# A change to a kernel

A Trainium2 kernel in raw Bass. Each change is traced through the code before it is run; then its result is given, and at the end why.

## The inputs

From the reference program:

~~~python
kernel_name = 'mk_adaln_d1_jaxref_r4_5d569c'
~~~

The reference program's inputs, by name, type and shape:

~~~text
L0_attn_x: float32 [4, 2048, 256]
L0_attn_head_dim_mask: int32 [128]
L0_attn_w_q: float32 [256, 128]
L0_attn_w_k: float32 [256, 128]
L0_attn_w_v: float32 [256, 128]
L0_attn_w_o: float32 [128, 256]
L0_ffn_shared_gate: float32 [512, 256]
L0_ffn_shared_up: float32 [512, 256]
L0_ffn_shared_down: float32 [256, 512]
L0_ffn_gate_w: float32 [8, 256, 512]
L0_ffn_up_w: float32 [8, 256, 512]
L0_ffn_down_w: float32 [8, 512, 256]
L0_ffn_router_w: float32 [8, 256]
L0_ffn_routing_bias: float32 [8]
L0_c: float32 [4, 256]
L0_wmod: float32 [256, 1536]
~~~

## The kernel

This version passes the check below. Parts that the changes do not touch are left out, as marked.

~~~python
from contextlib import ExitStack
from itertools import chain
import numpy as np
import concourse.bass as bass
from concourse import mybir
F32 = mybir.dt.float32
F32R = mybir.dt.float32r
BF16 = mybir.dt.bfloat16
I32 = mybir.dt.int32
U32 = mybir.dt.uint32
ALU = mybir.AluOpType
ACT = mybir.ActivationFunctionType
AX_X = mybir.AxisListType.X
P = 128
# ... lines 15 to 17 left out
def product(pe, out, l_hi, l_lo, r_hi, r_lo, first=True, last=True):
# ... lines 19 to 21 left out
def hold(eng, d, semaphore, value):
    eng.wait_ge(semaphore, value)
    eng.sem_inc(d.passed, 1)
def attention_phase(nc, d, x, cT_in, wmod, wqkv, wo, mask, router_w, router_bias):
    NB, S, H = x.shape
    D = P
    HC = H // P
    NT = S // P
    GQ = 256
    NG = S // GQ
    ALL = NB * NG
# ... lines 33 to 37 left out
    with ExitStack() as ctx:
        sb = lambda n, s, t: ctx.enter_context(nc.sbuf_tensor(n, s, t))
        sem = lambda n: ctx.enter_context(nc.semaphore(n))
# ... lines 41 to 43 left out
        y_bank = ctx.enter_context(nc.psum_tensor("y_bank", [P, 512], F32))
        rows, ident = d.mod_rows, d.ident
# ... lines 46 to 108 left out
        x_mm, vt_done, hT_hi_done, hT_lo_done = sem("x_mm"), sem("vt_done"), sem("hT_hi_done"), sem("hT_lo_done")
# ... lines 110 to 115 left out
        y_mm, x1_done = sem("y_mm"), sem("x1_done")
# ... lines 117 to 158 left out
        def _(sp):
            def chunk(m):
# ... lines 161 to 168 left out
            def store_piece(i):
                sp.wait_ge(piece_split, 2 * i + 2)
                o = W * (i % 3)
                for part, src in enumerate((piece_hi[:].bitcast(F32), piece_raw[:])):
                    sp.dma_start(d.w_parts[i // 3, :, part, o:o + W], src).then_inc(piece_out, 16)
# ... lines 174 to 183 left out
            sp.dma_start(d.bias[:], router_bias.to_broadcast([P, d.E])).then_inc(d.router_loaded, 16)
# ... lines 185 to 211 left out
        def _(pool):
            d.set_constants(pool)
            def reciprocal_deviation(m):
                pool.wait_ge(stats_done, 4 * m + 4)
                pool.tensor_scalar(veps[:, m % 3, :], mv[:, m % 3, :, 1], EPS, None, ALU.add).then_inc(rstd_done, 1)
# ... lines 217 to 219 left out
            def normalise(m):
                pool.wait_ge(rstd_done, 2 * m + 2)
                for t in range(2):
                    pool.tensor_scalar(XS[:, m % 3, t, :], XS[:, m % 3, t, :], mv[:, m % 3, t, 0:1],
                                       rstd[:, m % 3, t:t + 1], ALU.subtract, ALU.mult).then_inc(xhat_done, 1)
# ... lines 225 to 229 left out
            def bounded(gate, n):
                pool.tensor_scalar(sign[:], gate, 0.0, 2.0, ALU.is_ge, ALU.mult).then_inc(row_fix, 1)
# ... lines 232 to 234 left out
                pool.tensor_tensor(gate, gate, sign[:], ALU.mult).then_inc(row_fix, 1)
                pool.wait_ge(row_fix, n + 3)
                pool.tensor_scalar(gate, gate, FLOOR, None, ALU.max).then_inc(row_fix, 1)
                pool.wait_ge(row_fix, n + 4)
                pool.tensor_tensor(gate, gate, sign[:], ALU.mult).then_inc(row_fix, 1)
                pool.wait_ge(row_fix, n + 5)
            def output_weights(b):
                if b >= 2:
                    pool.wait_ge(y_mm, NG * (b - 1))
                pool.tensor_tensor(wo_gated[:], wo_masked[:], rows[:, b, 0:H], ALU.mult).then_inc(wo_split, 1)
# ... lines 245 to 258 left out
            pool.tensor_scalar(row_buf[:, 1, 0:H], row_buf[:, 1, 0:H], 1.0, None, ALU.add).then_inc(row_fix, 1)
# ... lines 260 to 289 left out
        def _(act):
            def turned(m):
# ... lines 292 to 294 left out
                for c in range(HC):
                    act.activation(vt[:, m % 2, GQ * c:GQ * c + GQ], x_home(m)[:, GQ * c:GQ * c + GQ], ACT.Identity,
                                   scale=mod_cols[:, 1, c, m // NG:m // NG + 1],
                                   bias=mod_cols[:, 0, c, m // NG:m // NG + 1]).then_inc(vt_done, 1)
            def rows_high(m):
                act.wait_ge(vt_done, 2 * m + 2)
# ... lines 301 to 382 left out
        def _(pe):
            def turn_rows(m):
                if m > NG:
                    pe.wait_ge(vq_lo_done, 2 * m)
                elif m >= 2:
                    pe.wait_ge(vt_done, 2 * m - 2)
# ... lines 389 to 452 left out
            def scores(G, c, h):
                b = G // NG
                if c == 0 and h == 0:
                    pe.wait_ge(k_lo_done, NG * (b + 1))
                    pe.wait_ge(vq_lo_done, 2 * G + 2)
                if G == 0 and c == 0 and h == 1:
                    pe.wait_ge(vq_lo_done, 2 * NG)
                for j in range(2):
                    o = PAIR * h + 512 * j
                    mm = product(pe, s_pair[h][:, 512 * j:512 * j + 512],
                                 qT_hi[:, G % QS, P * c:P * c + P], qT_lo[:, G % QS, P * c:P * c + P],
                                 kT_hi[b % 2][:, o:o + 512], kT_lo[b % 2][:, o:o + 512])
                    mm.then_inc(s_mm, 1)
# ... lines 466 to 490 left out
            def project(G):
# ... lines 492 to 494 left out
                if has_m(G + 1 + NG + 1):
                    pe.wait_ge(vt_done, 2 * (G + 1 + NG + 2))
# ... lines 497 to 501 left out
                mm.then_inc(y_mm, 1)
# ... lines 503 to 537 left out
        def _(dve):
# ... lines 539 to 545 left out
            def normalise(m):
                dve.wait_ge(rstd_done, 2 * m + 2)
                for t in range(2):
                    dve.tensor_scalar(XS[:, m % 3, t, :], XS[:, m % 3, t, :], mv[:, m % 3, t, 0:1],
                                      rstd[:, m % 3, t:t + 1], ALU.subtract, ALU.mult).then_inc(xhat_done, 1)
# ... lines 551 to 559 left out
            def values_queries_low(m):
# ... lines 561 to 565 left out
                dve.scalar_tensor_tensor(out=lo, in0=vq_home(m)[:, GQ:2 * GQ], scalar=SCALE, in1=hi.bitcast(F32),
                                         op0=ALU.mult, op1=ALU.subtract).then_inc(vq_lo_done, 1)
            statistics(0)
            dve.wait_ge(silu_c, 1)
            dve.tensor_scalar(ce[:], ce[:], 1.0, None, ALU.add).then_inc(silu_c, 1)
# ... lines 571 to 573 left out
            dve.tensor_tensor(cT[:], cT[:], ce[:], ALU.mult).then_inc(silu_c, 1)
# ... lines 575 to 579 left out
            dve.tensor_scalar(mod_cols[:, 1], cols[:, 1], 1.0, None, ALU.add).then_inc(mod_fix, 1)
# ... lines 581 to 591 left out
            dve.tensor_scalar(wo_masked[:], wo_raw, mask_f[:], None, ALU.mult).then_inc(w_split, 1)
# ... lines 593 to 619 left out
            def denominators(G):
                dve.wait_ge(exp_done, 4 * G + 4)
                dve.tensor_reduce(den[:, G % 2, :], esum[:, G % 2, :, :], AX_X, ALU.add).then_inc(den_done, 1)
# ... lines 623 to 627 left out
            def residual(G):
                dve.wait_ge(y_mm, G + 1)
                dve.wait_ge(den_done, 2 * G + 2)
                dve.wait_ge(xr_in[G % 3], 16 * (G // 3 + 1))
                for c in range(2):
                    tile = XR[:, G % 3, c, :]
                    dve.scalar_tensor_tensor(out=tile, in0=y_bank[:, H * c:H * c + H],
                                             scalar=rden[:, G % 2, c:c + 1], in1=tile,
                                             op0=ALU.mult, op1=ALU.add).then_inc(x1_done, 1)
# ... lines 637 to 689 left out
def inside(n, count):
    return not isinstance(n, int) or 0 <= n < count
def gated_blocks(ctx, nc, d, tag, count, H, I):
    HC, IC = H // P, I // P
# ... lines 694 to 696 left out
    sem = lambda n: ctx.enter_context(nc.semaphore(f"{tag}_{n}"))
    f.bank = [ctx.enter_context(nc.psum_tensor(f"{tag}_bank{i}", [P, 512], F32)) for i in range(8)]
    g_bank, u_bank, a_bank, x_bank = f.bank[0:4]
    f.y_bank = f.bank[4:6]
# ... lines 701 to 707 left out
    f.y_mm, f.y_out = sem("y_mm"), sem("y_out")
    of_rows = lambda columns: x_bank[:, 0:P * columns].rearrange("p (c t) -> p c t", t=P)
    def pair_rows(t, k):
        return t[:, k // 2 % 2, :, k % 2, :]
    def both_rows(t, k):
        first = k // 2 % 2
        return t[:, first:3:2 - first, :, k % 2, :]
    def block_rows(t, par):
# ... lines 716 to 724 stand in the diff
        mm.then_inc(f.xT_mm, 1)
    def pe_turn_products(pe, m, j, par):
        pe.wait_ge(f.prod_done, m + 1)
        if inside(m - 1, count):
# ... lines 729 to 739 left out
    def pe_pair_gate_up(pe, m, k, weights, up_free, value, beside=iter(())):
# ... lines 741 to 744 left out
        for out, hi, lo, done in ((g_bank, *weights[0], f.gate_mm), (up_home(k), *weights[1], f.up_mm)):
            if done is f.up_mm and value > 0:
                pe.wait_ge(up_free, value)
            for i in range(HALF_IC):
                o = P * (HALF_IC * (k % 2) + i)
                for c in range(HC):
                    x_hi, x_lo = flat(xT_hi, c), flat(xT_lo, c)
                    w_hi, w_lo = hi(c)[:, o:o + P], lo(c)[:, o:o + P]
                    for n, (w, x) in enumerate(((w_hi, x_hi), (w_hi, x_lo), (w_lo, x_hi))):
# ... lines 754 to 757 left out
                        small = next(beside, None)
                        if small:
                            small()
    def pe_down(pe, m, par, weights, free, value):
        pe.wait_ge(f.aT_lo_done, m + 1)
        pe.wait_ge(free, value)
# ... lines 764 to 767 left out
        mm.then_inc(f.y_mm, 1)
    def pe_pair_down(pe, m, k, third, weights, parts=(0, 1)):
# ... lines 770 to 777 left out
        if parts[-1] == 1:
            mm.then_inc(f.y_mm, 1)
# ... lines 780 to 807 left out
    def dve_pair_products_low(dve, m, at):
        dve.wait_ge(f.aT_hi_done, m + 1)
        dve.tensor_tensor(aT_lo[:, at, :], prod[:], aT_hi[:, at, :].bitcast(F32),
                          ALU.subtract).then_inc(f.aT_lo_done, 1)
    def dve_products(dve, m, up):
# ... lines 813 to 816 left out
        dve.tensor_tensor(prod[:], silu_g[:], up[:, 0:I], ALU.mult).then_inc(f.prod_done, 1)
    f.pair_rows, f.up_home, f.u_bank = pair_rows, up_home, u_bank
    f.pe_turn_rows, f.pe_turn_products, f.pe_gate_up, f.pe_down = pe_turn_rows, pe_turn_products, pe_gate_up, pe_down
# ... lines 820 to 823 left out
    f.dve_products_low, f.dve_pair_products_low = dve_products_low, dve_pair_products_low
    return f
def join_statistics(dve, d, b):
# ... lines 827 to 831 left out
    dve.tensor_tensor(both, mean(0), mean(1), ALU.add).then_inc(d.moments, 1)
    dve.tensor_tensor(squares, second(0), second(1), ALU.add).then_inc(d.moments, 1)
    dve.wait_ge(d.moments, 5 * b + 3)
    dve.scalar_tensor_tensor(out=gap, in0=gap, scalar=(d.row - 4) / 4.0, in1=gap,
                             op0=ALU.mult, op1=ALU.mult).then_inc(d.moments, 1)
    dve.wait_ge(d.moments, 5 * b + 4)
    dve.tensor_tensor(squares, squares, gap, ALU.add).then_inc(d.moments, 1)
def deviations(pool, d, b):
    tb = slice(d.TB * b, d.TB * b + d.TB)
    pool.wait_ge(d.moments, 5 * b + 5)
    pool.tensor_scalar(d.mean_gap[:, tb], d.squares[:, tb], 1.0 / (d.row - 4), EPS, ALU.mult, ALU.add
# ... lines 843 to 845 left out
def offsets(dve, d, first, last):
    tb = slice(d.TB * first, d.TB * last + d.TB)
    dve.wait_ge(d.rstd_done, 2 * last + 2)
    dve.scalar_tensor_tensor(out=d.offset[:, tb], in0=d.mean_sum[:, tb], scalar=-0.5, in1=d.rstd[:, tb],
                             op0=ALU.mult, op1=ALU.mult).then_inc(d.offset_done, 1)
def keep_busy(pe, d, out, n):
    for _ in range(n):
        pe.matmul(out[:, 0:4 * P].rearrange("p (k n) -> p k n", k=4), d.before[:],
                  d.ones[:].unsqueeze(1).to_broadcast([P, 4, P]), start=True, stop=True)
def columns_of(parts, lo_at, o, n):
    return lambda c: parts[:, o + n * c:o + n * c + n], lambda c: parts[:, lo_at + o + n * c:lo_at + o + n * c + n]
def ffn_phase(nc, d, out):
    E, I, W, ROW = d.E, d.I, d.piece, d.row
    H = ROW - 4
    HC, IC = H // P, I // P
    NB, NT, TB = d.NB, d.NT, d.TB
    T = P * NT
    STEPS = d.steps
    ALL = STEPS + d.extra
    B = d.blocks
    NBLK = B - 1
    L0 = ALL + NBLK
    LATE = NT - ALL
    GROUPS = len(d.groups)
    GS = STEPS // GROUPS
# ... lines 871 to 877 stand in the diff
    with ExitStack() as ctx:
        sb = lambda n, s, t: ctx.enter_context(nc.sbuf_tensor(n, s, t))
        sem = lambda n: ctx.enter_context(nc.semaphore(n))
        f = gated_blocks(ctx, nc, d, "f", L0 + LATE, H, I)
# ... lines 882 to 885 left out
        SLOT = 2 * GS * ROW
        in_slot = lambda ap: ap.rearrange("p (s t h) -> p s t h", s=2, t=GS)
        of_two = lambda ap: ap.rearrange("p (a n) -> p a n", a=2)
        more = sb("more_rows", [P, 2 * SLOT], F32)
        h_rows = [in_slot(part[:, SLOT * i:SLOT * i + SLOT]) for part in (spare, more) for i in range(2)]
# ... lines 891 to 897 left out
        assert o + 6 * H <= 2 * SLOT
        rstd, offset = d.rstd, d.offset
        ride = sb("ride", [P, 2, 4], F32)
        is_first = sb("is_first", [P, 2], F32)
        score = sb("score", [P, 2], F32)
        goes_to = sb("goes_to", [P, 2, 1], I32)
        slots = d.w_all[:, 0, 0:SLOTS * C * H].bitcast(F32).rearrange("p (r t h) -> p r t h", r=SLOTS, t=C)
        three = lambda n, t=F32: sb(n, [P, GS, 2, E], t)
# ... lines 906 to 909 left out
        best1, code1, best2, code2, total, gap, place2 = (
            sb(n, [P, GS, 2], F32) for n in ("best1", "code1", "best2", "code2", "total", "gap", "place2"))
        base = sb("base", [P, GROUPS + 1, E], F32)
        place_i = sb("place_i", [P, 2, NT], I32)
        count = sb("count", [P, E], F32)
# ... lines 915 to 919 left out
        PLAN_GROUP = GROUPS - 3
# ... lines 921 to 930 left out
        single_done, vt_done = sem("single_done"), sem("f_vt_done")
        gy_done, biased_done = sem("gy_done"), sem("biased_done")
        logit_mm, logit_done, prob_done = sem("logit_mm"), sem("logit_done"), sem("prob_done")
        route, rank_mm, placed = sem("route"), sem("rank_mm"), sem("placed")
        sent = [sem(f"sent{i}") for i in range(RING)]
        free_known, padded, plan = sem("free_known"), sem("padded"), sem("plan")
        h_in = [sem("h_in0"), sem("h_in1")]
# ... lines 938 to 944 stand in the diff
        SCORED = CHOSEN + 6
        ROUTE = SCORED + 6
        PLAN = 20 + E - 1
# ... lines 948 to 954 stand in the diff
        def steps(eng, step):
            for j in range(4):
                step(j, j % 2)
            with eng.Fori(2, NBLK // 2 - 1) as i:
# ... lines 959 to 962 left out
        def both_halves(m, o):
            b = m // TB
            return rows[:, b:b + NB // 2 + 1:NB // 2, o:o + H]
        def rows_at(m):
            return h_rows[m // GS % RING][:, :, m % GS, 0:H]
        def local(m):
            return m if m < ALL else m - L0
        def third(m):
            return m % 3 if m < ALL else (m - L0 + 2) % 3
        def step_of(s):
            return STEPS + s if s < d.extra else L0 + s - d.extra
        def single_norm(s):
            return early_norm[:, s % 2, :] if s < d.extra else late_norm[:, s % 2, :]
        def single_vt(s):
            return early_vt[:, s % 2, :] if s < d.extra else late_vt[:, s % 2, :]
        def shared_count(m):
            return m + 1 if m < ALL else ALL + m - L0 + 1
# ... lines 980 to 982 left out
        def _(sp):
            sp.dma_start(rows[:, :, 0:H], d.mod_d.rearrange("o (b n) -> o b n", b=NB)[:, :, 3 * H:4 * H]
                         .to_broadcast([P, NB, H])).then_inc(gate_loaded, 16)
# ... lines 986 to 989 left out
            for semaphore, value in d.x1_stored:
                sp.wait_ge(semaphore, value)
            for b in range(NB):
                if b not in d.first_half:
                    d.load_rows(sp, b)
            sp.wait_ge(d.s_const, d.n_tables)
            sp.dma_start(d.x_rows[d.spare_row:d.spare_row + P * E, :].rearrange("(e p) h -> p e h", p=P),
# ... lines 997 to 1002 stand in the diff
                sp.dma_start(d.x_rows[ds(row, P), :], d.pad[:]).then_inc(padded, 16)
            for b in range(NB):
                sp.wait_ge(x_loaded[b], 16)
            sp.wait_ge(gate_loaded, 80)
            sp.wait_ge(plan, PLAN)
            sp.wait_ge(f.xT_mm, ALL)
            sp.wait_ge(gy_done, ALL)
            for i in range(2):
                sp.wait_ge(sent[i], ONCE * (GROUPS // RING))
            sp.wait_ge(d.w_ready, 16)
            for e in range(1, E):
                if e >= 2:
                    end = sp.value_load(d.ends_i[0:1, e - 2:e - 1], min_val=0, max_val=NBLK)
                    hold(sp, d, f.y_mm, end + ALL)
                for k in range(PIECES):
                    part, o = k % 2, PIECE * (k // 2)
                    sp.dma_start(d.w_all[:, e % 2, 3 * W * part + o:3 * W * part + o + PIECE].bitcast(F32),
# ... lines 1020 to 1041 stand in the diff
            deviations(pool, d, NB - 1)
            for g, (first, size) in enumerate(d.groups):
                pool.wait_ge(rows_ready, first + size)
                pool.wait_ge(placed, 2 * g + 2)
                for i in range(size):
                    for part in range(2):
                        n = STEPS * part + first + i
                        for k in range(2):
                            pool.indirect_dma_start(
                                d.x_rows, bass.IndirectOffsetOnAxis(ap=place_i[:, k, n:n + 1], axis=0),
                                h_rows[g % RING][:, part, i, :], None).then_inc(sent[g % RING], 16)
            pool.wait_ge(padded, 16 * (E + 1))
            pool.wait_ge(plan, PLAN)
            for i in range(RING):
                pool.wait_ge(sent[i], ONCE * (GROUPS // RING))
            def load(j, par):
                row = pool.value_load(d.table[0:1, 0, at(j)], min_val=0, max_val=d.all_rows - P)
                pool.dma_start(h[:, par, :], d.x_rows[ds(row, P), :]).then_inc(h_in[par], 16)
            def scatter(j, par):
                if inside(j - 1, NBLK):
# ... lines 1062 to 1068 stand in the diff
                    hold(pool, d, f.xT_mm, j + ALL + 1)
                    load(j + 2, par)
                if inside(j - 2, NBLK):
# ... lines 1072 to 1084 stand in the diff
                if m % TB == 0:
                    act.wait_ge(offset_done, m // TB + 1)
                    for k in (m // TB, m // TB + NB // 2):
                        act.wait_ge(x_loaded[k], 16)
                g = m // GS
                if m % GS == 0 and g >= RING:
                    act.wait_ge(sent[g % RING], ONCE * (g // RING))
                for part in range(2):
                    n = m + STEPS * part
                    act.activation(rows_at(m)[:, part, :], Z[:, d.home(n), :], ACT.Identity, scale=rstd[:, n:n + 1],
                                   bias=offset[:, n:n + 1]).then_inc(norm_done, 1)
            def normalise_single(s):
                if s >= 2:
                    act.wait_ge(f.xT_mm, step_of(s - 2) + 1)
                n = STEPS + s
                act.activation(single_norm(s), Z[:, d.home(n), :], ACT.Identity, scale=rstd[:, n:n + 1],
                               bias=offset[:, n:n + 1]).then_inc(single_done, 1)
            def single_high(s):
                m = step_of(s)
                b = (STEPS + s) // TB
# ... lines 1105 to 1109 left out
                for c in range(HC):
                    act.activation(single_vt(s)[:, P * c:P * c + P], x_bank[:, P * c:P * c + P], ACT.Identity,
                                   scale=d.mod_cols[:, 1, c, b:b + 1], bias=d.mod_cols[:, 0, c, b:b + 1]
                                   ).then_inc(vt_done, 1)
                act.wait_ge(vt_done, HC * s + HC)
# ... lines 1115 to 1121 left out
            for n in range(ALL):
                if n + 3 < STEPS:
                    normalise(n + 3)
                elif n + 3 < ALL:
# ... lines 1126 to 1136 left out
                if n < STEPS and n % GS == GS - 2:
                    act.wait_ge(logit_done, n // GS + 1)
                    act.activation(probs[:], logits[:], ACT.Sigmoid).then_inc(prob_done, 1)
            def output(j, par):
                act.wait_ge(f.y_mm, j + ALL + 1)
                act.wait_ge(told, 3 * j + 3)
# ... lines 1143 to 1161 left out
            for i in range(LATE):
# ... lines 1163 to 1170 left out
                else:
                    f.act_pair_products_high(act, m - 1, third(m - 1))
                if i + 2 < LATE:
                    single_high(s + 2)
                f.act_silu(act, m)
            f.act_pair_products_high(act, L0 + LATE - 1, third(L0 + LATE - 1))
        @block.tensor
        def _(pe):
            def router(n):
                def small(part, c, low):
                    x = (f.xT_lo if low else f.xT_hi)[:, 2 if part else n // 2 % 2, c, n % 2, :]
                    o = 4 * E * (n % GS) + 2 * E * part
# ... lines 1183 to 1186 left out
                    if part == 1 and c == HC - 1:
                        mm.then_inc(logit_mm, 1)
                order = [(0, False)] + [(c, True) for c in range(HC)] + [(c, False) for c in range(1, HC)]
                return iter([lambda part=part, c=c, low=low: small(part, c, low)
                             for part in range(2) for c, low in order])
# ... lines 1192 to 1203 left out
                mm.then_inc(rank_mm, 1)
            def turn(m):
                if m < STEPS:
                    ap = rows_at(m)
                    f.pe_turn_rows(pe, m, 2 * HC, lambda c: ap[:, c // HC, P * (c % HC):P * (c % HC) + P],
# ... lines 1209 to 1215 stand in the diff
            def down_block(j, par, weights):
                if inside(j - 2, NBLK):
                    f.pe_down(pe, j + ALL, par, weights, y_copied, j - 1)
                else:
                    f.pe_down(pe, j + ALL, par, weights, f.y_out, j + ALL - 1)
            def bank_free(m):
                if m >= L0 and m - 2 < L0:
                    pe.wait_ge(y_copied, m - ALL - 1)
                elif m >= 2:
                    pe.wait_ge(f.y_out, shared_count(m - 2))
# ... lines 1226 to 1230 left out
            def third_of(m):
                base = m - local(m)
                return lambda k: third(base + k)
# ... lines 1234 to 1239 left out
            for n in range(ALL):
                if n + 2 < ALL:
                    turn(n + 2)
                elif n + 1 == ALL:
                    turn_block(0, 0)
                if n % 2 and n >= 3:
                    down_pair(n - 3)
                if n + 1 < STEPS:
                    pe.wait_ge(f.xT_lo_done, n + 2)
                    if n and (n + 1) % GS == 0:
# ... lines 1250 to 1256 stand in the diff
                def columns(o, n):
                    return lambda c: d.w_all[:, ds(e & 1, 1), o + n * c:o + n * c + n]
                return [(columns(W * k, n), columns(3 * W + W * k, n)) for k, n in enumerate((I, I, H))]
            def experts(i):
# ... lines 1261 to 1263 left out
            def step(j, par):
# ... lines 1265 to 1267 left out
                if inside(j - 2, NBLK):
                    down_block(j - 2, par, weights_of(who[par]))
                elif inside(j - 1, NBLK):
                    down_pair(ALL - 2)
                if inside(j - 1, NBLK):
# ... lines 1273 to 1276 left out
                if inside(j + 1, NBLK):
# ... lines 1278 to 1280 left out
                if isinstance(j, int) and j >= NBLK - 2:
                    turn(L0 + j - (NBLK - 2))
            steps(pe, step)
            for i in range(LATE):
                m = L0 + i
# ... lines 1286 to 1289 left out
                if i + 2 < LATE:
# ... lines 1291 to 1293 left out
                if i == 1:
                    f.pe_pair_gate_up(pe, m, i, shared_weights, f.aT_lo_done, L0)
                else:
                    f.pe_pair_gate_up(pe, m, i, shared_weights, f.prod_done, m - 1 if i else m)
            last = L0 + LATE - 2
            for k in range(2):
                pe.wait_ge(f.aT_lo_done, last + k + 1)
# ... lines 1301 to 1305 left out
        def _(dve):
            def scale(m):
                dve.wait_ge(norm_done, 2 * m + 2)
                dve.tensor_tensor(rows_at(m), rows_at(m), both_halves(m, 2 * H),
                                  ALU.mult).then_inc(scaled_done, 1)
            def shift(m):
                dve.wait_ge(scaled_done, m + 1)
                dve.tensor_tensor(rows_at(m), rows_at(m), both_halves(m, H),
                                  ALU.add).then_inc(rows_ready, 1)
# ... lines 1315 to 1319 left out
            def add_logits(g):
                if g == 0:
                    dve.wait_ge(d.router_loaded, 32)
                dve.wait_ge(logit_mm, GS * (g + 1))
                parts = l_bank[:, 0:4 * E * GS].rearrange("p (q k e) -> p q k e", k=2, e=E)
                by_tile = lambda v: v[:, :, :, :].rearrange("p t s e -> p (t s) e")
                dve.tensor_tensor(by_tile(biased), parts[:, :, 0, :], bias[:].unsqueeze(1).to_broadcast([P, 2 * GS, E]),
                                  ALU.add).then_inc(biased_done, 1)
                dve.wait_ge(biased_done, g + 1)
                dve.tensor_tensor(by_tile(logits), parts[:, :, 1, :], by_tile(biased), ALU.add).then_inc(logit_done, 1)
            def gated(m):
                dve.wait_ge(f.y_mm, m + 1)
                if m == 0:
                    dve.wait_ge(gate_loaded, 80)
                dve.tensor_tensor(gys[m >= L0][:, m % 2, :], f.y_bank[m % 2][:, 0:H], rows[:, tile_of(m) // TB, 0:H],
                                  ALU.mult).then_inc(f.y_out, 1)
            def shared_out(m):
                dve.wait_ge(f.y_out, shared_count(m))
                z = Z[:, d.home(tile_of(m)), :]
                dve.tensor_tensor(z, gys[m >= L0][:, m % 2, :], z, ALU.add).then_inc(gy_done, 1)
# ... lines 1340 to 1352 left out
            def choose_first(g):
                if g == 0:
                    dve.wait_ge(d.s_const, d.n_tables)
                dve.wait_ge(prob_done, g + 1)
                routed(dve.tensor_reduce(two_d(best1), three_d(probs), AX_X, ALU.max))
                routed(dve.tensor_tensor(three_d(same), three_d(probs), wide(best1), ALU.is_equal))
                routed(dve.tensor_tensor(three_d(coded), three_d(same), codes, ALU.mult))
                routed(dve.tensor_reduce(two_d(code1), three_d(coded), AX_X, ALU.max))
                routed(dve.tensor_tensor(three_d(pick1), three_d(coded), wide(code1), ALU.is_equal))
                routed(dve.scalar_tensor_tensor(out=three_d(rest), in0=three_d(pick1), scalar=-4.0,
                                                in1=three_d(probs), op0=ALU.mult, op1=ALU.add))
            def choose_second(g):
                routed(dve.tensor_reduce(two_d(best2), three_d(rest), AX_X, ALU.max))
                routed(dve.tensor_tensor(three_d(same), three_d(rest), wide(best2), ALU.is_equal))
                routed(dve.tensor_tensor(three_d(coded), three_d(same), codes, ALU.mult))
                routed(dve.tensor_reduce(two_d(code2), three_d(coded), AX_X, ALU.max))
                routed(dve.tensor_tensor(three_d(pick2), three_d(coded), wide(code2), ALU.is_equal))
                routed(dve.tensor_tensor(three_d(chosen_bf), three_d(pick1), three_d(pick2), ALU.add))
                assert r[0] == ROUTE * g + CHOSEN
            def scores(g):
                first, size = d.groups[g]
                routed(dve.tensor_tensor(two_d(total), two_d(best1), two_d(best2), ALU.add))
                routed(dve.reciprocal(two_d(total), two_d(total)))
                routed(dve.tensor_tensor(two_d(gap), two_d(best1), two_d(best2), ALU.subtract))
                routed(dve.tensor_copy(riding(g, 0), in_group(d.tokens[:], first, size)))
                routed(dve.tensor_tensor(riding(g, 2), best2[:], total[:], ALU.mult))
                routed(dve.tensor_tensor(riding(g, 3), gap[:], total[:], ALU.mult))
                assert r[0] == ROUTE * g + SCORED
            def place(g):
                first, size = d.groups[g]
                dve.wait_ge(rank_mm, g + 1)
                cols = 2 * size * E
                routed(dve.tensor_tensor(three_d(slot), r_bank[:, 0:cols].rearrange("p (t e) -> p t e", e=E),
                                         base[:, g, :].unsqueeze(1).to_broadcast([P, 2 * size, E]), ALU.add))
                routed(dve.tensor_tensor(base[:, g + 1, :], r_bank[:, cols:cols + E], base[:, g, :], ALU.add))
                for k, (pick, to) in enumerate(((pick1, riding(g, 1)), (pick2, place2[:]))):
                    routed(dve.tensor_tensor(three_d(coded), three_d(slot), three_d(pick), ALU.mult))
                    routed(dve.tensor_reduce(to, coded[:], AX_X, ALU.add))
                    dve.tensor_copy(in_group(place_i[:, k, :], first, size), to).then_inc(placed, 1)
# ... lines 1392 to 1406 stand in the diff
                ins.then_inc(plan, 1)
                p[0] += 1
                dve.wait_ge(plan, p[0])
            def plan_ends():
                dve.wait_ge(sent[PLAN_GROUP % RING], ONCE * (PLAN_GROUP // RING + 1))
                op(dve.tensor_tensor(count[:], base[:, GROUPS, :], d.first_row[:, 0:E], ALU.subtract))
                op(dve.tensor_tensor(over, count[:].unsqueeze(2).to_broadcast([P, E, d.most]),
                                     c.limits[:].unsqueeze(1).to_broadcast([P, E, d.most]), ALU.is_gt))
                op(dve.tensor_reduce(nblocks[:], over, AX_X, ALU.add))
                op(dve.tensor_copy(ends[:], nblocks[:]))
                for e in range(1, E):
                    op(dve.tensor_tensor(ends[:, e:e + 1], ends[:, e - 1:e], nblocks[:, e:e + 1], ALU.add))
            def plan_experts():
                op(dve.memset(starts[:, 0:1], 0.0))
                op(dve.tensor_copy(starts[:, 1:E + 1], ends[:]))
                op(dve.scalar_tensor_tensor(out=moved[:], in0=starts[:], scalar=-float(P), in1=d.first_row[:, 0:E + 1],
                                            op0=ALU.mult, op1=ALU.add))
                op(dve.tensor_tensor(jump[:], moved[:, 1:E + 1], moved[:, 0:E], ALU.subtract))
                op(dve.tensor_tensor(behind, c.numbers[:].unsqueeze(2).to_broadcast([P, B, E]),
                                     ends[:].unsqueeze(1).to_broadcast([P, B, E]), ALU.is_ge))
                op(dve.memset(expert_of[:, 0:2], 0.0))
                op(dve.tensor_reduce(expert_of[:, 2:], behind[0:1, :, 0:E - 1], AX_X, ALU.add))
# ... lines 1429 to 1432 left out
                for k in (2, 1, 0):
                    op(dve.scalar_tensor_tensor(out=packed[:, k], in0=so_far, scalar=float(E), in1=digit[k],
                                                op0=ALU.mult, op1=ALU.add))
                    so_far = packed[:, k]
                op(dve.tensor_copy(d.table[:, 1, 0:B // 2], packed[:, 0]))
            def plan_rows():
                op(dve.tensor_tensor(behind, behind, jump[:].unsqueeze(1).to_broadcast([P, B, E]), ALU.mult))
                op(dve.tensor_reduce(moved_by[:], behind, AX_X, ALU.add))
                op(dve.tensor_tensor(d.block_rows[:], c.own_rows[:], moved_by[:], ALU.add))
                op(dve.tensor_copy(d.table[:, 0], d.block_rows[0:1]))
                op(dve.tensor_copy(d.ends_i[:], ends[0:1]))
                assert p[0] == PLAN, p[0]
            def rides(j, par):
                if inside(j - 2, NBLK):
                    dve.wait_ge(told, 3 * j - 3)
                dve.wait_ge(h_in[par], 16 * half(j, par) + 16)
                dve.tensor_copy(ride[:, par, :], h[:, par, H:H + 4]).then_inc(ride_done, 1)
            def tell(j, par):
                dve.wait_ge(ride_done, j + 1)
                if inside(j - 2, NBLK):
                    hold(dve, d, y_sent[par], 16 * half(j, par))
# ... lines 1454 to 1473 stand in the diff
            scale(1)
            shift(1)
            f.dve_both_low(dve, 0, 0)
            scale(2)
# ... lines 1478 to 1480 left out
            for n in range(ALL):
                if n == 2:
                    offsets(dve, d, NB - 1, NB - 1)
                if n + 3 < STEPS:
                    scale(n + 3)
                if n >= 3:
                    gated(n - 3)
                if n + 3 < STEPS:
                    shift(n + 3)
                if n >= 3:
                    shared_out(n - 3)
                if n >= 1:
                    f.dve_pair_products_low(dve, n - 1, third(n - 1))
                if n + 2 < STEPS:
                    f.dve_both_low(dve, n + 2, n + 2)
                elif n + 2 < ALL:
                    single_low(n + 2 - STEPS)
                elif n + 1 == ALL:
# ... lines 1499 to 1514 stand in the diff
                    gated(j + ALL - 3)
                if inside(j - 1, NBLK):
                    f.dve_products_low(dve, j + (ALL - 1), 1 - par)
                else:
                    f.dve_pair_products_low(dve, ALL - 1, third(ALL - 1))
                if inside(j + 1, NBLK):
                    f.dve_rows_low(dve, j + (ALL + 1), 1 - par)
                if not inside(j - 3, NBLK):
                    shared_out(j + ALL - 3)
                f.dve_products(dve, j + ALL, f.u_bank)
                if inside(j - 1, NBLK):
                    tell(j - 1, 1 - par)
                if inside(j + 1, NBLK):
                    rides(j + 1, 1 - par)
                if isinstance(j, int) and j >= NBLK - 2:
# ... lines 1530 to 1562 stand in the diff
                shared_out(m)
def constants(nc, d, sb, sem, E, NBLK):
    d.ident = sb("ident", [P, P], F32)
    d.minus_half = sb("minus_half", [P, 16], F32)
    d.before = sb("before", [P, P], BF16)
    d.ones = sb("ones", [P, P], BF16)
    d.codes = sb("codes", [P, E], F32)
    d.first_row = sb("first_row", [P, E + 1], F32)
# ... lines 1571 to 1575 left out
    sets += [(d.codes[:, e:e + 1], float(E - e)) for e in range(E)]
    sets += [(d.first_row[:, e:e + 1], float(d.capacity * e)) for e in range(E + 1)]
# ... lines 1578 to 1589 left out
        pool.wait_ge(d.s_const, d.n_const)
    def set_tables(pool):
        H = d.row - 4
        count = lambda out, step, n, base, by_row: pool.iota(
            out, pattern=[[step, n]], base=base, channel_multiplier=by_row,
# ... lines 1595 to 1603 stand in the diff
    d.set_constants = set_constants
    d.set_tables = set_tables
def layer(nc, x, mask, cT_in, wmod, wqkv, wo, shared_gate, shared_up, shared_down, router_w, router_bias,
          gate_w, up_w, down_w, out):
    d = Namespace()
    NB, S, H = x.shape
    E = router_w.shape[2]
    T = NB * S
    TOP = 2
    d.NB, d.NT, d.E = NB, T // P, E
    d.capacity = T + P
    d.spare_row = E * d.capacity
    d.all_rows = d.spare_row + E * P
    d.most = T // P
    d.blocks = TOP * T // P + E
    I = shared_gate.shape[2]
    d.piece = H * I // P
    d.row = H + 4
# ... lines 1622 to 1635 stand in the diff
    d.matrices += [one_row(a[e]) for e in range(E) for a in (gate_w, up_w, down_w)]
    with ExitStack() as ctx:
        sb = lambda n, s, t: ctx.enter_context(nc.sbuf_tensor(n, s, t))
        sem = lambda n: ctx.enter_context(nc.semaphore(n))
        d.mod_rows = sb("mod_rows", [P, NB, 3 * H], F32)
        d.stats1 = sb("stats1", [P, T // P, 6], F32)
        d.mean_gap, d.mean_sum, d.squares, d.rstd, d.offset = (
            sb(n, [P, T // P], F32) for n in ("mean_gap", "mean_sum", "squares", "rstd1", "offset1"))
# ... lines 1644 to 1656 left out
        sb("z_region", [P, T // P, H], F32)
        d.z_at = nc.sbuf_base - 4 * T // P * H
        sb("w_region", [P, 6 * d.piece], F32)
        d.w_shared_at = nc.sbuf_base - 24 * d.piece
        d.Z = nc.alloc_sbuf_tensor_at("Z", [P, T // P, H], F32, offset=d.z_at)
# ... lines 1662 to 1664 left out
        d.home = lambda n: d.TB * batches.index(n // d.TB) + n % d.TB
        def load_rows(sp, b):
            t = d.home(d.TB * b)
            sp.dma_start(d.Z[:, t:t + d.TB, :], d.x1[S * b:S * b + S, :].rearrange("(t p) h -> p t h", p=P)
# ... lines 1669 to 1675 left out
        d.tokens = sb("tokens", [P, d.NT], F32)
        d.pad = sb("pad", [P, d.row], F32)
# ... lines 1678 to 1687 left out
    H = a["wmod"].shape[0]
# ... lines 1689 to 1716 left out
~~~

## The check

Each version is built for the chip and then run in the instruction-level simulator with its race detector on. The run must end, and the outputs must be finite and agree with the reference within bounds. A version can fail by a data race, a semaphore race, a deadlock, NaN or inf, wrong values, a read of memory that it has not written, or a refusal by the build. The simulator fills memory that was never written with NaN and refuses most reads of bytes that still belong to an earlier tile. The race detector takes semaphore waits and drains, with what follows from them, as order. Queue order serves between TensorE's matmuls and transposes, except in the row-tile case below; on another engine it does not order a compute instruction's write after an earlier compute instruction's read, whatever the distance. It also counts as data races, when nothing orders them, two engines on one PSUM bank and 32-partition quadrant, reads included; two matmuls from different row tiles of one tiling mode into one bank and quadrant; and two Pool instructions in which different Q7 cores both read or both write the same 16 partitions, the cores being counted from each operand's start partition. A wait on an engine's compute instruction covers its earlier compute instructions. Most reads of SBUF or PSUM bytes last written under another tensor's name are refused, padding included.

## Change 1, to the kernel above

~~~diff
--- before.py
+++ after.py
@@ -716,9 +716,11 @@
         return t[:, 2, :, par, :]
     def up_home(k):
         return (u_bank, a_bank)[k % 2]
-    def pe_turn_rows(pe, m, columns, rows, ready, value):
+    def pe_turn_rows(pe, m, columns, rows, ready, value, free=None, taken=0):
         pe.wait_ge(ready, value)
-        if inside(m - 1, count):
+        if free is not None:
+            pe.wait_ge(free, taken)
+        elif inside(m - 1, count):
             pe.wait_ge(f.xT_lo_done, m)
         for c in range(columns):
             mm = pe.transpose(x_bank[:, P * c:P * c + P], rows(c), d.ident[:])
@@ -871,7 +873,22 @@
     RING = d.ring
     C = 2
     CHUNKS = NT // C
+    ZEROS = 16
     SLOTS = 8
+    chunk_order, chunks_of = [], []
+    resting = iter(range(ALL // C))
+    for i in range(LATE):
+        chunks_of.append([])
+        goal = (CHUNKS - 2) * max(0, i - 2) // (LATE - 3)
+        if i >= 4 and i % 2 == 0:
+            chunks_of[i].append((ALL + i - 4) // C)
+        while len(chunk_order) + len(chunks_of[i]) < goal:
+            chunks_of[i].append(next(resting))
+        first = len(chunk_order)
+        chunk_order += chunks_of[i]
+        chunks_of[i] = list(range(first, len(chunk_order)))
+    chunk_order += [CHUNKS - 2, CHUNKS - 1]
+    assert sorted(chunk_order) == list(range(CHUNKS))
     PIECE = I
     PIECES = 6 * W // PIECE
     Z, rows = d.Z, d.mod_rows
@@ -938,7 +955,7 @@
         y_sent = [sem("y_sent0"), sem("y_sent1")]
         y_copied, ride_done, told = sem("y_copied"), sem("ride_done"), sem("told")
         y_in = [sem(f"y_in{i}") for i in range(SLOTS)]
-        y_sum = [sem(f"y_sum{i}") for i in range(SLOTS)]
+        zeroed = sem("zeroed")
         gated_done, out_done, stored = sem("gated"), sem("out_done"), sem("stored")
         block = ctx.enter_context(nc.Block())
         CHOSEN = 12
@@ -948,7 +965,7 @@
         ONCE = 16 * 2 * 2 * GS
         LOG_E = E.bit_length() - 1
         shared_weights = [columns_of(d.w_shared, 3 * W, W * k, n) for k, n in enumerate((I, I, H))]
-        y_v = d.y_rows[0:2 * T, :].rearrange("(k t p) h -> k p t h", k=2, p=P)
+        y_v = d.y_rows[0:T, :].rearrange("(t p) h -> p t h", p=P)
         half = lambda j, par: j // 2 if isinstance(j, int) else (j - par) // 2
         def at(j):
             return slice(j, j + 1) if isinstance(j, int) else ds(j, 1)
@@ -997,6 +1014,11 @@
                          d.pad[:].unsqueeze(1).to_broadcast([P, E, ROW])).then_inc(padded, 16)
             sp.dma_start(d.w_all[:, 0, :].bitcast(F32), d.w_parts[1].rearrange("p a n -> p (a n)")
                          ).then_inc(d.w_ready, 16)
+            for k in range(ZEROS):
+                sp.dma_start(y_v[:, NT // ZEROS * k:NT // ZEROS * (k + 1), :],
+                             d.pad[:, 0:H].unsqueeze(1).to_broadcast([P, NT // ZEROS, H])).then_inc(zeroed, 16)
+                sp.wait_ge(zeroed, 16 * k + 16)
+            sp.dma_start(d.y_rows[T:T + P, :], d.pad[:, 0:H]).then_inc(zeroed, 16)
             sp.wait_ge(free_known, 1)
             for e in range(E):
                 row = sp.value_load(free_i[0:1, e:e + 1], min_val=0, max_val=d.all_rows - P)
@@ -1020,22 +1042,25 @@
                                  d.w_parts[e + 1, :, part, o:o + PIECE]).then_inc(d.w_ready, 16)
                     sp.wait_ge(d.w_ready, 16 * (PIECES * (e - 1) + k + 2))
             def load(k):
-                sp.dma_start(slots[:, k % SLOTS], y_v[0, :, C * k:C * k + C, :]).then_inc(y_in[k % SLOTS], 16)
+                n = C * chunk_order[k]
+                sp.dma_start(slots[:, k % SLOTS], y_v[:, n:n + C, :]).then_inc(y_in[k % SLOTS], 16)
             sp.wait_ge(f.y_mm, L0)
             for par in range(2):
                 sp.wait_ge(y_sent[par], 16 * ((NBLK + 1 - par) // 2))
             for k in range(SLOTS):
                 load(k)
-            for k in range(CHUNKS):
+            for k in range(CHUNKS - 1):
                 sp.wait_ge(out_done, k + 1)
-                if k == CHUNKS - 1:
-                    sp.wait_ge(gy_done, NT)
-                n = C * k
+                n = C * chunk_order[k]
                 sp.dma_start(out[n // TB, :, n % TB:n % TB + C, :], Z[:, d.home(n):d.home(n) + C, :]
                              ).then_inc(stored, 16)
                 if k + SLOTS < CHUNKS:
                     load(k + SLOTS)
-            sp.wait_ge(stored, 16 * CHUNKS)
+            n = C * chunk_order[CHUNKS - 1]
+            for t in range(C):
+                sp.wait_ge(gy_done, ALL + t + 1)
+                sp.dma_start(out[n // TB, :, n % TB + t, :], Z[:, d.home(n + t), :]).then_inc(stored, 16)
+            sp.wait_ge(stored, 16 * (CHUNKS - 1 + C))
         @block.gpsimd
         def _(pool):
             d.set_tables(pool)
@@ -1062,7 +1087,7 @@
                     hold(pool, d, y_sent[1 - par], 16 * half(j - 1, 1 - par) + 16)
                 hold(pool, d, y_copied, j + 1)
                 pool.indirect_dma_start(d.y_rows, bass.IndirectOffsetOnAxis(ap=goes_to[:, par, :], axis=0),
-                                        y[:, par, :], None).then_inc(y_sent[par], 16)
+                                        y[:, par, :], None, compute_op=ALU.add).then_inc(y_sent[par], 16)
             def step(j, par):
                 if inside(j + 2, NBLK):
                     pool.wait_ge(ride_done, j + 1)
@@ -1072,13 +1097,10 @@
                     scatter(j - 2, par)
             load(0, 0)
             load(1, 1)
+            pool.wait_ge(zeroed, 16 * ZEROS + 16)
             steps(pool, step)
             scatter(NBLK - 2, NBLK % 2)
             scatter(NBLK - 1, (NBLK - 1) % 2)
-            for k in range(CHUNKS):
-                pool.wait_ge(y_in[k % SLOTS], 16 * (k // SLOTS + 1))
-                pool.dma_start(slots[:, k % SLOTS], y_v[1, :, C * k:C * k + C, :], accum_op=ALU.add
-                               ).then_inc(y_sum[k % SLOTS], 16)
         @block.scalar
         def _(act):
             def normalise(m):
@@ -1209,7 +1231,9 @@
                                    rows_ready, m + 1)
                 else:
                     s = tile_of(m) - STEPS
-                    f.pe_turn_rows(pe, m, HC, lambda c: single_norm(s)[:, P * c:P * c + P], single_done, s + 1)
+                    after_single = s not in (0, d.extra)
+                    f.pe_turn_rows(pe, m, HC, lambda c: single_norm(s)[:, P * c:P * c + P], single_done, s + 1,
+                                   vt_done if after_single else None, HC * s)
             def turn_block(j, par):
                 f.pe_turn_rows(pe, j + ALL, HC, lambda c: h[:, par, P * c:P * c + P], h_in[par],
                                16 * half(j, par) + 16)
@@ -1250,7 +1274,7 @@
                         pe.wait_ge(logit_done, (n + 1) // GS)
                 smalls = chain(router(0), router(1)) if n == 0 else router(n + 1) if n + 1 < STEPS else iter(())
                 f.pe_pair_gate_up(pe, n, n, shared_weights, f.prod_done, n - 1, smalls)
-                if n % GS == 0 and 1 <= n // GS <= GROUPS:
+                if n % GS == 1 and 1 <= n // GS <= GROUPS:
                     ranks(n // GS - 1)
             pe.wait_ge(plan, PLAN)
             def weights_of(e):
@@ -1392,15 +1416,8 @@
                 assert r[0] == ROUTE * (g + 1)
             def routing(n):
                 g, i = (n - GS + 1) // GS, (n - GS + 1) % GS
-                if 0 <= g < GROUPS - 1:
+                if 0 <= g < GROUPS:
                     (choose_first, choose_second, scores, place)[i](g)
-                elif g == GROUPS - 1 and i == 0:
-                    choose_first(g)
-                elif g == GROUPS - 1 and i == 1:
-                    choose_second(g)
-                    scores(g)
-                elif g == GROUPS - 1 and i == 2:
-                    place(g)
             p = [0]
             c = d.consts
             def op(ins):
@@ -1454,20 +1471,30 @@
                 dve.tensor_tensor(is_first[:, par:par + 1], ride[:, par, 1:2], d.block_rows[:, at(j)],
                                   ALU.is_equal).then_inc(told, 1)
                 dve.wait_ge(told, 3 * j + 1)
-                dve.scalar_tensor_tensor(out=goes_to[:, par, :], in0=is_first[:, par:par + 1], scalar=-float(T),
-                                         in1=ride[:, par, 0:1], op0=ALU.mult, op1=ALU.add).then_inc(told, 1)
+                dve.tensor_copy(goes_to[:, par, :], ride[:, par, 0:1]).then_inc(told, 1)
                 dve.scalar_tensor_tensor(out=score[:, par:par + 1], in0=is_first[:, par:par + 1],
                                          scalar=ride[:, par, 3:4], in1=ride[:, par, 2:3],
                                          op0=ALU.mult, op1=ALU.add).then_inc(told, 1)
             def gate_chunk(k):
-                dve.wait_ge(y_sum[k % SLOTS], 16 * (k // SLOTS + 1))
-                gate = rows[:, C * k // TB, 0:H].unsqueeze(1).to_broadcast([P, C, H])
+                dve.wait_ge(y_in[k % SLOTS], 16 * (k // SLOTS + 1))
+                c = chunk_order[k]
+                if C * c >= ALL and k < CHUNKS - 1:
+                    dve.wait_ge(f.y_out, shared_count(L0 + C * c + C - 1 - ALL))
+                gate = rows[:, C * c // TB, 0:H].unsqueeze(1).to_broadcast([P, C, H])
                 dve.tensor_tensor(slots[:, k % SLOTS], slots[:, k % SLOTS], gate, ALU.mult).then_inc(gated_done, 1)
             def output_chunk(k):
-                own = Z[:, d.home(C * k):d.home(C * k) + C, :]
-                dve.wait_ge(gy_done, max(ALL, C * k + C if k < CHUNKS - 1 else C * k))
+                n = C * chunk_order[k]
+                own = Z[:, d.home(n):d.home(n) + C, :]
+                dve.wait_ge(gy_done, ALL)
                 dve.wait_ge(gated_done, k + 1)
                 dve.tensor_tensor(own, own, slots[:, k % SLOTS], ALU.add).then_inc(out_done, 1)
+            def add_late(i):
+                k = chunk_order.index((ALL + i) // C)
+                m = L0 + i
+                dve.wait_ge(f.y_mm, m + 1)
+                dve.wait_ge(y_in[k % SLOTS], 16 * (k // SLOTS + 1))
+                part = slots[:, k % SLOTS, (ALL + i) % C, :]
+                dve.tensor_tensor(part, f.y_bank[m % 2][:, 0:H], part, ALU.add).then_inc(f.y_out, 1)
             dve.tensor_copy(base[:, 0, :], d.first_row[:, 0:E]).then_inc(d.base_set, 1)
             scale(0)
             shift(0)
@@ -1499,16 +1526,16 @@
                     rides(0, 0)
                     f.dve_rows_low(dve, ALL, 0)
                 routing(n)
-                if n == STEPS + 1:
+                if n == STEPS + 2:
                     dve.tensor_copy(free_i[:], base[0:1, GROUPS, :]).then_inc(free_known, 1)
                 f.dve_products(dve, n, f.up_home(n))
                 if n < STEPS and n % GS == GS - 2:
                     add_logits(n // GS)
-                if n == STEPS + 2:
+                if n == STEPS + 3:
                     plan_ends()
-                if n == STEPS + 3:
+                if n == STEPS + 4:
                     plan_experts()
-                if n == STEPS + 4:
+                if n == STEPS + 5:
                     plan_rows()
             def step(j, par):
                 if not inside(j - 3, NBLK):
@@ -1530,33 +1557,26 @@
                     single_low(d.extra + j - (NBLK - 2))
             steps(dve, step)
             tell(NBLK - 1, (NBLK - 1) % 2)
-            chunk = 0
             for i in range(LATE):
                 m = L0 + i
                 if i >= 3:
-                    gated(m - 3)
+                    add_late(i - 3)
                 if i == 0:
                     f.dve_products_low(dve, m - 1, (NBLK - 1) % 2)
                 else:
                     f.dve_pair_products_low(dve, m - 1, third(m - 1))
                 if i + 2 < LATE:
                     single_low(d.extra + i + 2)
-                if i >= 3:
-                    shared_out(m - 3)
                 f.dve_products(dve, m, f.up_home(i))
-                while 2 * (chunk + 1) <= 3 * (i - 2) and C * chunk + C - ALL <= i - 2:
-                    gate_chunk(chunk)
-                    output_chunk(chunk)
-                    chunk += 1
+                for k in chunks_of[i]:
+                    gate_chunk(k)
+                    output_chunk(k)
             last = L0 + LATE - 1
-            gated(last - 2)
-            shared_out(last - 2)
             f.dve_pair_products_low(dve, last, third(last))
-            assert chunk == CHUNKS - 2, chunk
-            gate_chunk(CHUNKS - 2)
-            output_chunk(CHUNKS - 2)
-            gate_chunk(CHUNKS - 1)
-            output_chunk(CHUNKS - 1)
+            add_late(LATE - 3)
+            for k in (CHUNKS - 1, CHUNKS - 2):
+                gate_chunk(k)
+                output_chunk(k)
             for m in (last - 1, last):
                 gated(m)
                 dve.wait_ge(out_done, CHUNKS)
@@ -1595,9 +1615,9 @@
             allow_small_or_imprecise_dtypes=True).then_inc(d.s_const, 1)
         count(c.numbers[:], 1, NBLK, 0, 0)
         count(c.own_rows[:], P, NBLK, 0, 1)
-        count(d.tokens[:], P, d.NT, P * d.NT, 1)
+        count(d.tokens[:], P, d.NT, 0, 1)
         pool.memset(d.pad[:, 0:H], 0.0).then_inc(d.s_const, 1)
-        count(d.pad[:, H:H + 1], 1, 1, 2 * P * d.NT, 1)
+        count(d.pad[:, H:H + 1], 1, 1, P * d.NT, 1)
         pool.memset(d.pad[:, H + 1:H + 2], -1.0).then_inc(d.s_const, 1)
         pool.memset(d.pad[:, H + 2:H + 4], 0.0).then_inc(d.s_const, 1)
         pool.wait_ge(d.s_const, d.n_tables)
@@ -1622,14 +1642,14 @@
     d.TB = S // P
     d.early = NB // 2
     d.steps = T // P // 2
-    d.extra = 8
+    d.extra = 10
     d.ring = 4
     chunk = 4
     d.groups = [(n, chunk) for n in range(0, d.steps, chunk)]
     d.x1 = nc.dram_tensor("x1", (T, H), F32, kind="Internal").ap()
     d.x_rows = nc.dram_tensor("x_rows", (d.all_rows, d.row), F32, kind="Internal").ap()
     d.mod_d = nc.dram_tensor("mod_d", (1, NB * 4 * H), F32, kind="Internal").ap()
-    d.y_rows = nc.dram_tensor("y_rows", (TOP * T + P, H), F32, kind="Internal").ap()
+    d.y_rows = nc.dram_tensor("y_rows", (T + P, H), F32, kind="Internal").ap()
     d.w_parts = nc.dram_tensor("w_parts", (E + 1, P, 2, 3 * d.piece), F32, kind="Internal").ap()
     one_row = lambda a: a.rearrange("p a b -> p (a b)")
     d.matrices = [one_row(a) for a in (shared_gate, shared_up, shared_down)]
~~~

### Trace

1. Hunks in order.
- `pe_turn_rows`: optional wait `free`/`taken` in place of the `xT_lo_done` wait; touches `x_bank`.
- Constants: `ZEROS`, `chunk_order`, `chunks_of`.
- Semaphores: `y_sum` goes, `zeroed` comes. `y_v` covers T rows.
- SP: 17 zeroing DMAs into `d.y_rows`; loads and stores follow `chunk_order`; the last chunk is stored tile by tile.
- Pool: the scatter gets `compute_op=ALU.add` and a wait on `zeroed`; the accumulate loads go.
- PE: singles wait on `vt_done`; `ranks` moves to `n % GS == 1`.
- DVE: routing spread over four steps, plan one step later, `goes_to` a plain copy, `gate_chunk`/`output_chunk` by index, new `add_late`, new late loop and tail.
- Tables: `tokens` base 0, pad id `P * NT`. `extra` 8 to 10, `y_rows` T+P rows.

2. Sizes. The old `assert chunk == CHUNKS - 2` fixes a relation. With S = 2048 (TB = 16) and NT = 64: STEPS 32, old ALL 40, old LATE 24. At i = 23, `2*(chunk+1) <= 63` and `2*chunk+2-40 <= 21` end at chunk = 30 = CHUNKS-2, so NT = 64 fits. It is taken as the example. New values: ALL 42, LATE 22, CHUNKS 32, GROUPS 8, GS 4.

3. Can a single's transpose overwrite `x_bank` too early? For s ≥ 1 in each run, it waits `vt_done >= HC*s`, the completion of single s-1's activations, which read `x_bank`. For s = 0 or s = `d.extra` the old `xT_lo_done` wait stays. Is the `vt` slot s%2 still free when rewritten? In the late loop, `act_pair_products_high(m - 1)` comes before `single_high(s + 2)`. Its waits are left out. If it waits for the product it reads, DVE's `dve_products(m-1)` follows `single_low` of the preceding single in DVE order, and a wait covers earlier instructions. No fault is shown there.

4. Chunk order. goal = 30*max(0,i-2)//19. i=3 gives 1, i=4 gives 3, i=5 gives 4, i=10 gives 12, i=21 gives 30. Late chunks enter at i = 4,6,...,20: (42+i-4)//2 = 21..29, nine of them. `resting` holds 0..20, twenty-one. 9+21 = 30, then 30 and 31 are appended, so the sorted assert holds.

5. Zeroing. SP posts 16 DMAs of 4 tiles each and one of P rows: 17*16 = 272 = `16 * ZEROS + 16`, which pool awaits before any scatter. The source `d.pad` is ready by `wait_ge(d.s_const, d.n_tables)`. These DMAs wait on nothing that the scatters do. Closed.

6. Accumulating scatters. The Trainium skill's DMA page says a repeated index in one DMA loses addends, and that two accumulates on the same bytes need a semaphore between them. Within a block one expert's tokens are distinct, and pad rows carry T+p, which stay distinct over at most 128 consecutive rows. Between blocks, scatter j holds on `y_sent[1 - par]` for j-1. Both hold. Indices reach at most T+127, inside T+P rows.

7. Tell. `told` still gets three increments per block, so `3*j+3` holds. Token t*128+p is exact in fp32, and the copy to I32 keeps it. The first-choice score still uses `ride[1]` against `block_rows`.

8. Routing. Group 7: `choose_first` at n=31, then 32, 33, and `place` at 34. `ranks(7)` runs at PE n=33, after choose_second at DVE n=32; `place(7)` awaits `rank_mm` 8. `free_i` is copied at n=34 after place, and the plan takes n=35, 36, 37, below ALL-1 = 41. `plan_ends` waits `sent[1]` at two rounds, which group 5 completes. Closed.

9. `add_late`. At i=3 it takes chunk 21 at index 1, loaded at the start. At i=9 chunk 24 has index 11, so `load(11)` needs `out_done` 4, while nine chunks are already out. At i=21 chunk 30 has index 30 and needs `out_done` 23, with 28 out. `gate_chunk` for chunk 21 awaits `shared_count` = 44 = 42 + 2 increments of `y_out`. All reachable.

10. The tail runs
`for k in (CHUNKS - 1, CHUNKS - 2): gate_chunk(k); output_chunk(k)`.
The helper bodies count by index: `gate_chunk` ends with `.then_inc(gated_done, 1)`, and `output_chunk` does `dve.wait_ge(gated_done, k + 1)`. Is the reversed order compatible? After the late loop, k = 0..29 have given `gated_done` = 30. `gate_chunk(31)` raises it to 31. `output_chunk(31)` waits for 32. The only remaining increment is `gate_chunk(30)`, which stands behind that wait in DVE's own stream. No other printed line increments `gated_done`; inside the late loop each k equals the number already gated, so those waits match exactly.
Thus DVE stops at 31 < 32. This does not depend on NT: the count is CHUNKS-1 and the wait is CHUNKS.

11. Could `gate_chunk(31)` fail earlier? It awaits `y_in[7]` at 16*4. `load(31)` is issued after `out_done` 24, so it arrives. For k = CHUNKS-1 the `y_out` wait is skipped, as its two tiles are added later through `gated`. The stall is therefore at the next wait.

12. A second consequence, had the wait been passable: SP's k = 30 trip waits `out_done >= 31`, which `output_chunk(31)` would meet before chunk 30 is written to Z. That would be a race, but it lies behind the stall. SP's actual state is `out_done` = 30, so it waits for ever as well, and the final stores never go out.

13. Weighing. The scatter, the zeroing, the routing shift and the late adds close on printed lines, apart from the left-out waits in the activation helpers and the unseen signature of `indirect_dma_start`. The `gated_done` count is certain on every schedule: DVE waits for an increment that only its own later instruction can give. Forecast: a deadlock at `output_chunk(CHUNKS - 1)`.

Verdict before the run: it deadlocks (chance of passing: 3 in 100).

### Result

The version deadlocked.

~~~text
DeadlockException: Deadlock detected!
simulate(): machine quiescent with 6 timeline(s) still parked — deadlock:
  Core 0: DVE waits for an instruction of its own.
  The program has branches, so an instruction said to be still to come may never run.
  Core 0: DVE is stuck at I-17628 (TensorTensor, kernel.py:1490): gated (Sem214) is 31 and must be >= 32. DVE I-17631 (TensorTensor, kernel.py:1484) would add 1, but comes 2 instructions after this wait, on the same engine.
  Core 0: ACT is stuck at I-17651 (EventSemaphore, just after kernel.py:794): barrier_Pool_Activation_PE_DVE_SP_release (Sem97) is 0 and must be >= 1. PL I-17660 (EventSemaphore) would add 4, but comes 1 instruction after I-17659, where PL is stuck.
  Core 0: PL is stuck at I-17659 (EventSemaphore, just after kernel.py:1089): barrier_Pool_Activation_PE_DVE_SP_gather (Sem96) is 2 and must be >= 4. SP I-17656 (Drain, just after kernel.py:1062) would add 1, but comes 4 instructions after I-9555, where SP is stuck; 1 more instruction would add to it.
  Core 0: PE is stuck at I-17653 (EventSemaphore, just after kernel.py:21): barrier_Pool_Activation_PE_DVE_SP_release (Sem97) is 0 and must be >= 1. PL I-17660 (EventSemaphore) would add 4, but comes 1 instruction after I-17659, where PL is stuck.
  Core 0: SP is stuck at I-9555 (DMACopy, kernel.py:1055): out_done (Sem215) is 30 and must be >= 31. DVE I-17628 (TensorTensor, kernel.py:1490) would add 1, but DVE is stuck at it; 1 more instruction would add to it.
~~~

## Trying a fix

Step 10 of the trace names it: `gated` is 31 and must be >= 32 in `output_chunk(CHUNKS - 1)`; the missing increment is `gate_chunk(CHUNKS - 2)`. SP's `out_done` 30 of 31 is step 12's state. Ascending order suits both counters; other printed calls already ascend.

~~~diff
--- before.py
+++ after.py
@@ -1575,5 +1575,5 @@
             f.dve_pair_products_low(dve, last, third(last))
             add_late(LATE - 3)
-            for k in (CHUNKS - 1, CHUNKS - 2):
+            for k in (CHUNKS - 2, CHUNKS - 1):
                 gate_chunk(k)
                 output_chunk(k)
~~~

`gated_done` reaches 31, then 32, just before each matching wait. `out_done` 31 now means chunk 30 is in Z, as SP's store expects. `gate_chunk(30)` needs `y_out` 62, which `add_late(LATE - 3)` has given. The tail then reaches `gy_done` 43 and 44, which SP awaits. No space or count is added. The remaining risk is a race or wrong value, in left-out lines or the accumulating scatters, that the stall hid. Chance of passing: 87 in 100.

The patched version passed the check.

The run confirms that the tail gets past both waits and that the simulator finds no second fault behind them; the patched version was not run on a chip. The patch cures the fault. It gives up the reversed tail: chunk 31 no longer stands between `add_late(LATE - 3)` and the chunk that needs it. One way of keeping that order would be to change the counts in `output_chunk` and in SP's store loop together.

## Why change 1 failed

The deciding rule is that an in-order engine cannot meet a wait with its own later instruction; it follows from the code and the message. Before the change the tail took `CHUNKS - 2` before `CHUNKS - 1`, so calls and indices agreed. The Trainium skill's page on debugging hangs names unsatisfiable semaphore waits as a cause of hangs, so a chip would hang too (not run).

The trace in hindsight. The forecast was right. Step 10 decided it, and step 12 also predicted where SP stops. Recounted and holding: indices 0 to 29 in the late loop, `load(31)` after `out_done` 24, and `add_late(18)` on index 30 with 28 chunks out. The message's counts agree with `CHUNKS` = 32, which step 2 inferred from the old assert. Step 3 rested on left-out waits and step 13 on an unseen signature; the patched version keeps those lines and passes the check, which settles them for the simulator only.

To carry over. When a change alters the order in which indexed steps run, compare each `index + 1` wait, on whichever engine it stands, with the order in which the increments are issued, since the semaphore counts calls and not indices. A wait whose missing increment stands behind it on its own engine never ends; a count that another step has filled lets a reader on another engine through before its data is written.
